# Four chained attention layers over a batch of eight images

A Trainium2 kernel in raw Bass, and a series of changes to it. Each change is traced through the code, then its result is given.

`plans()` writes five event lists; the third is repeated by `eng.Fori`, and each engine walks the same list in order. A group turns slots into scores on the tensor engine, exponentials in four `prob` slots, and values that trail through the queue `late`; GpSimd sums the probabilities into `acc`. After a group's last values, `pending` schedules its `finish` (matmuls that read `acc`), `invert` and `scale`, while convolution and normalisation pieces are placed between scores. Side pieces, `maxrow` and `finish` alternate over two PSUM side banks by their rank in `SIDE`. Semaphores order the engines, and the wait values in `program` are computed from event ranks and counts in the plan, with registers as bases in the steady turn.

## The inputs

The reference program's inputs, by name, type and shape:

~~~text
x: float32 [8, 256, 32, 32]
L0_conv_gn_scale: float32 [256]
L0_conv_gn_bias: float32 [256]
L0_conv_qkv_w: float32 [768, 256]
L0_conv_qkv_b: float32 [768]
L0_conv_proj_w: float32 [256, 256]
L0_conv_proj_b: float32 [256]
L1_conv_Wa: float32 [192, 256]
L1_conv_Wo: float32 [256, 128]
L1_conv_gamma: float32 [1]
L2_conv_gn_weight: float32 [256]
L2_conv_gn_bias: float32 [256]
L2_conv_qkv_weight: float32 [768, 256]
L2_conv_qkv_bias: float32 [768]
L2_conv_proj_weight: float32 [256, 256]
L2_conv_proj_bias: float32 [256]
L3_conv_gamma: float32 [256]
L3_conv_beta: float32 [256]
L3_conv_w_qkv: float32 [768, 256]
L3_conv_w_out: float32 [256, 256]
L3_conv_b_out: float32 [256]
~~~

## The kernel

This version passes the check below. Parts that the changes do not touch are left out, as marked.

~~~python
from contextlib import ExitStack
import concourse.bass as bass
from concourse import mybir
F32 = mybir.dt.float32
F32R = mybir.dt.float32r
BF16 = mybir.dt.bfloat16
ALU = mybir.AluOpType
ACT = mybir.ActivationFunctionType
AX_X = mybir.AxisListType.X
P = 128
B = 8
C = 256
N = 1024
T = C // P
HEADS = 8
DH = C // HEADS
HPT = P // DH
QW = 512
NQ = N // QW
KC = N // P
QT = QW // P
HC1 = 32
VC1 = C // 2
EPS = 1e-5
SCALE = float(DH) ** -0.5
SPLIT = 3 * DH
MAXROW = SPLIT
ROWS = MAXROW + 2 * HPT
SCORE_BANKS = 2
MAX_BANKS = 3
SIDE_BANKS = 2
PROB_SLOTS = 4
POOLED = 8
STEPS = {1: KC // HPT, 2: KC, 3: KC}
MAXIMA = {1: QT * NQ, 2: HPT * QT * NQ, 3: HPT * QT * NQ}
LAG = HPT
FINISH_AFTER = 4
INVERT_AFTER = 6
SCALE_AFTER = 9
SCALED = 16
LAST_PIECE = 30
COLS = {name: T * i for i, name in enumerate(
    ["gn0_scale", "gn0_bias", "bv0", "proj0_b", "gn2_scale", "gn2_bias", "bq2", "bk2", "bv2", "proj2_b",
     "gn3_scale", "gn3_bias", "proj3_b", "gamma1"])}
IDENT, MEAN8, MEAN32, ZERO = 0, P, 2 * P, 3 * P
CONST_COLS = 3 * P + T
def normalise(layer):
    return ([("stats", layer, t, i) for t in range(T) for i in range(NQ)]
            + [("norm", layer), ("side", layer, "mean"), ("power", layer)]
            + [("apply", layer, t, i) for t in range(T) for i in range(NQ)])
def split_operand(layer, m):
    return [x for i in range(NQ) for x in (("side", layer, "qk", m, i), ("stack", layer, m, i))]
def side(layer, what, n):
    return [("side", layer, what, i) for i in range(n)]
def channel_attention(first):
    if first:
        return (normalise(0) + side(0, "rows", 2) + side(0, "turn", KC // 2))
    return ([("side", 0, "gram"), ("side", 0, "keys"), [("side", 0, "logits"), ("softmax0",)]]
            + [("side", 0, x) for x in ("attv", "attb", "projb", "mix")] + side(0, "out", T * NQ))
def before_layer1():
    return split_operand(1, 0) + side(1, "v", 2)
def after_layer1(rest=True):
    more = split_operand(2, 0) + split_operand(2, 1) + side(2, "v", KC // 2)
    return side(1, "out", T * NQ) + [("save",)] + normalise(2) + (more if rest else [])
def chunks(piece):
    if piece[0] != "side":
        return 1
    return {"qk": T, "v": T, "out": 1 if piece[1] == 1 else T, "gram": KC, "keys": T, "mix": T}.get(piece[2], 1)
def cut(pieces):
    return [x for piece in pieces for x in [("begin", c) + piece[1:] for c in range(chunks(piece) - 1)] + [piece]]
def spread(first, last, pieces):
    pieces = cut(pieces)
    return [(first + (last - first) * (2 * i + 1) // (2 * len(pieces)), x) for i, x in enumerate(pieces)]
def group_sequence():
# ... lines 75 to 80 left out
    gram_to_logits, from_attv = rest0[:3], rest0[3:]
    def at(slots, pieces):
        return [*zip(slots, pieces)]
    def gap(pieces):
        return (None, None, pieces, [])
    def rows(layer, g, slot):
        return (layer, g, None, None, slot, slot)
    def layer2(prior, following):
# ... lines 89 to 103 left out
        return [(2, 1, a, [(2, 2, 8, 32, 0, 23), rows(2, 2, 27), (2, 3, 0, 8, 24, 31)]),
                (2, 2, b, [(2, 3, 8, 32, 0, 23), rows(2, 3, 27)] + ([(3, 0, 0, 8, 24, 31)] if prior else [])),
                (2, 3, spread(0, end, c), after23)]
    def layer2_begins(pieces):
        return (2, 0, pieces, [(2, 1, 0, 32, 0, 23), rows(2, 1, 27), (2, 2, 0, 8, 24, 31)])
    layer1 = [(1, 0, [], [(1, 1, 0, 8, 0, 3), rows(1, 1, 6)]), (1, 1, [], [])]
    first = ([gap([("load",)] + channel_attention(True) + rest0 + split_operand(1, 0) + side(1, "v", 2))] + layer1
             + [gap(after_layer1())] + [layer2_begins(spread(0, 20, late2))])
    second = (layer2(False, True) + [gap(out2)] + layer1 + [gap(after_layer1())]
              + [layer2_begins(spread(0, 20, late2))])
    steady = (layer2(True, True)
              + [(3, 0, spread(0, 14, late3) + spread(SCALED, end, out2),
                  [(3, 1, 8, 16, 0, 7), (1, 0, 0, 8, 8, 15), rows(1, 0, 19), (1, 1, 0, 8, 16, 23), rows(1, 1, 27),
                   (3, 1, 16, 24, 24, 31)]),
                 (1, 0, [], [(3, 1, 24, 32, 0, 7)]),
                 (1, 1, [], [rows(3, 1, 3), (3, 2, 0, 8, 0, 7)]),
                 (3, 1, at((12, 13, 14, 15, 16), out1[:T * NQ + 1])
                  + at((17, 17, 18, 18, 19, 21, 24, 28, 29, 30, 31), out1[T * NQ + 1:]),
                  [(3, 2, 8, 32, 0, 23), rows(3, 2, 27), (3, 3, 0, 8, 24, 31)]),
                 (3, 2, spread(0, 20, early2), [(3, 3, 8, 32, 0, 23), rows(3, 3, 27), (2, 0, 0, 8, 24, 31)]),
                 (3, 3, spread(0, end, side(2, "v", KC // 2)),
                  [(2, 0, 8, 32, 0, 23), rows(2, 0, 27), (2, 1, 0, 8, 24, 31)]),
                 (2, 0, spread(0, 14, late2) + spread(SCALED, end, out3),
                  [(2, 1, 8, 32, 0, 23), rows(2, 1, 27), (2, 2, 0, 8, 24, 31)])])
    end3 = [(3, 2, [], [(3, 3, 8, 32, 0, 23), rows(3, 3, 27)]), (3, 3, [], []), gap(out3)]
    last2 = (layer2(True, False)
             + [(3, 0, spread(0, 14, late3) + spread(SCALED, end, out2),
                 [(3, 1, 8, 32, 0, 23), rows(3, 1, 27), (3, 2, 0, 8, 24, 31)]),
                (3, 1, [], [(3, 2, 8, 32, 0, 23), rows(3, 2, 27), (3, 3, 0, 8, 24, 31)])] + end3)
    last3 = ([gap(normalise(3) + early3 + side(3, "v", KC // 2)),
              (3, 0, spread(0, 20, late3), [(3, 1, 0, 32, 0, 23), rows(3, 1, 27), (3, 2, 0, 8, 24, 31)]),
              (3, 1, [], [(3, 2, 8, 32, 0, 23), rows(3, 2, 27), (3, 3, 0, 8, 24, 31)])] + end3)
    return [first, second, steady, last2, last3]
RUNS = [1, 1, B - 2, 1, 1]
STEADY = 2
def flat(pieces):
    return [x for piece in pieces for x in (piece if isinstance(piece, list) else [piece])]
def plans():
    out, late, pending = [], [], []
    clock = 0
    def close(plan, pieces):
        while [x[0] for x in plan if x[0] in ("begin", "side")][-1:] == ["begin"]:
            plan += flat([pieces.pop(0)[1]])
    def advance(plan):
        x = late.pop(0)
        plan.append(x)
        if x[0] == "values" and x[3] == STEPS[x[1]] - 1:
            plan.append(("evacuate",) + x[1:3])
            pending.extend((clock + after, (kind,) + x[1:3]) for kind, after in
                           (("finish", FINISH_AFTER), ("invert", INVERT_AFTER), ("scale", SCALE_AFTER)))
    turns = group_sequence()
    for groups in turns:
        plan = []
        for at, (layer, g, pieces, maxima) in enumerate(groups):
            if layer is None:
                while late:
                    advance(plan)
                plan += [x for _, x in pending] + flat(cut(pieces))
                pending.clear()
                if at + 1 < len(groups):
                    to = groups[at + 1][:2]
                    plan += [("max",) + to + (a,) for a in range(MAXIMA[to[0]])] + [("split",) + to, ("maxrow",) + to]
                continue
            slots = STEPS[layer] * HPT
            pieces = sorted(pieces, key=lambda x: x[0])
            for slot in range(slots):
                s, j = slot // HPT, slot % HPT
                plan.append(("score", layer, g, s, j))
                late.append(("values", layer, g, s) if j == HPT - 1 else ("value", layer, g, s, j))
                turning = []
                for to_layer, to_g, start, stop, low, high in maxima:
                    if start is None:
                        if slot == low:
                            turning.append(("maxrow", to_layer, to_g))
                    elif low <= slot <= high:
                        of, n = high - low + 1, stop - start
                        plan += [("max", to_layer, to_g, start + a)
                                 for a in range(n * (slot - low) // of, n * (slot - low + 1) // of)]
                        if slot == high and stop == MAXIMA[to_layer]:
                            plan.append(("split", to_layer, to_g))
                while pending and pending[0][0] <= clock:
                    x = pending.pop(0)[1]
                    (turning if x[0] == "finish" else plan).append(x)
                while pieces and (pieces[0][0] <= slot or slot == slots - 1):
                    plan += flat([pieces.pop(0)[1]])
                if turning:
                    close(plan, pieces)
                    plan += turning
                while j == HPT - 1 and len(late) > LAG:
                    advance(plan)
                clock += 1
        events = [x for x in plan if x[0] in ("begin", "side")]
        assert all(("side",) + x[2:] in (y, ("side",) + y[2:]) for x, y in zip(events, events[1:]) if x[0] == "begin")
        out.append(plan)
    assert not late and not pending
    return out
class Events:
    def __init__(self, all_plans, events_of, weight=lambda e: 1):
        self.rank, self.events, self.weight = [], [], weight
        for plan in all_plans:
            events = [x for e in plan for x in events_of(e)]
            self.events.append(events)
            rank, n = {}, 0
            for e in events:
                n += weight(e)
# ... lines 209 to 213 left out
    def number(self, turn, e):
        return self.start[turn.n] + self.events[turn.n].index(e)
    def events_before(self, turn, here):
        return sum(turn.place[e] < turn.place[here] for e in self.events[turn.n])
    def slot(self, turn, e):
        assert self.total[STEADY] % PROB_SLOTS == 0
        return self.number(turn, e) % PROB_SLOTS
class Turn:
    def __init__(self, eng, all_plans, n, used=()):
        self.eng, self.n, self.plan = eng, n, all_plans[n]
        self.place = {}
        for i, e in enumerate(self.plan):
            self.place[e] = i
        self.base, self.used = {}, set()
        if n == STEADY:
            name = eng.engine.name
            self.values = [eng.alloc_register(f"awaited{i}_{name}") for i in range(2)]
            for i, events in enumerate(used):
                self.base[events] = eng.alloc_register(f"before{i}_{name}")
                eng.reg_mov(self.base[events], events.start[n] + events.ahead)
    def value(self, events, more):
        if self.n != STEADY:
            return events.start[self.n] + events.ahead + more
        self.used.add(events)
        assert events in self.base, events.events[self.n][:3]
        if more == 0:
            return self.base[events]
        self.values.reverse()
        self.eng.reg_add(self.values[0], self.base[events], more)
        return self.values[0]
    def before(self, events):
        return self.value(events, 0)
    def after(self, events, e, less=0):
        return self.value(events, events.rank[self.n][e] - less)
    def until(self, events, here):
        n = sum(events.weight(e) for e in events.events[self.n] if self.place[e] < self.place[here])
        return self.value(events, n)
    def last(self, events, any_of, here, at=None):
        ranks = [events.rank[self.n][e] for e in any_of
                 if e in events.rank[self.n] and self.place[at or e] < self.place[here]]
        if ranks:
            return self.value(events, max(ranks))
        prior = [self.n - 1] + ([self.n] if self.n == STEADY else [])
        back = [events.total[i] - events.rank[i][e] for i in prior for e in any_of
                if i >= 0 and e in events.rank[i]]
        return self.value(events, -min(back)) if back else None
    def steps_back(self, starts, start, n):
        i = starts.events[self.n].index(start) - n
        if i >= 0:
            return starts.events[self.n][i]
        prior = [self.n - 1] + ([self.n] if self.n == STEADY else [])
        found = {starts.events[k][i] for k in prior if k >= 0}
        assert len(found) <= 1
        return found.pop() if found else None
    def end(self):
        assert self.used == set(self.base), [x.events[self.n][:2] for x in set(self.base) - self.used]
        for events, register in self.base.items():
            self.eng.reg_add(register, register, events.total[self.n])
def build(nc, x, wqk0T, wv0, wp0T, rows0, waT1, woT1, wqkv2T, wp2T, wqkv3T, wp3T, cols, consts, scratch, out):
    PLANS = plans()
    def when(test, weight=lambda e: 1):
        return Events(PLANS, lambda e: [e] if test(e) else [], weight)
    LOADS_X = when(lambda e: e[0] == "load", lambda e: 16)
    SAVES = when(lambda e: e[0] == "save", lambda e: 16)
    RELOADS = when(lambda e: e[0] == "reload", lambda e: 16)
    STORES = when(lambda e: e[0] == "store", lambda e: 16)
    SIDE = when(lambda e: e[0] in ("side", "maxrow", "finish"))
    assert SIDE.total[STEADY] % SIDE_BANKS == 0
    def bank_of(n, e):
        return (SIDE.start[n] + SIDE.rank[n][e] - 1) % SIDE_BANKS
    class SideEvents(Events):
        def __init__(self, bank):
            by_turn = [[e for e in SIDE.events[n] if bank_of(n, e) == bank] for n in range(len(PLANS))]
            super().__init__(by_turn, lambda e: [e])
    SIDES = [SideEvents(bank) for bank in range(SIDE_BANKS)]
    MAXES = when(lambda e: e[0] == "max")
    SCORES = when(lambda e: e[0] == "score")
    VALUES = when(lambda e: e[0] == "values")
    GROUPS = when(lambda e: e[0] == "finish")
    EVACUATED = when(lambda e: e[0] == "evacuate")
    SCALES = when(lambda e: e[0] == "scale")
    INVERTS = when(lambda e: e[0] == "invert")
    SPLITS = when(lambda e: e[0] == "split")
    ROWS_PLACED = when(lambda e: e[0] == "maxrow", lambda e: 16)
    NORMS = when(lambda e: e[0] == "norm")
    SOFTMAX0 = when(lambda e: e[0] == "softmax0")
    PIECES = when(lambda e: e[0] == "side" and e[2] == "qk")
    STEP_STARTS = when(lambda e: e[0] == "score" and e[4] == 0)
    def adds(e):
        if e[0] != "values":
            return []
        _, layer, g, s = e
        tiles = range(HPT * s, HPT * (s + 1)) if layer == 1 else [s]
        return [("add", layer, g, a) for a in tiles if a and (layer == 1 or a < POOLED)]
    ADDS = Events(PLANS, adds)
    STACKED = [Events(PLANS, lambda e, s=s: [e] if e[0] == "stack" and e[-1] % 2 == s else [],
                      lambda e: 16 * (7 if e[1] == 1 else 3)) for s in range(2)]
    OWN = {"stats": 1, "norm": 1, "softmax0": 4, "split": 3, "invert": 1}
    def own_steps(e):
        if e[0] == "side":
            return 2 if e[2] == "mean" else 0
        return OWN.get(e[0], 0)
    VSTEPS = when(own_steps, own_steps)
    PSTEPS = when(lambda e: e[0] == "power", lambda e: 6 if e[1] == 0 else 3)
    ctx = ExitStack()
    with ctx:
        def sb(name, shape, dt=F32):
            return ctx.enter_context(nc.sbuf_tensor(name, shape, dt))
        def sem(name):
            return ctx.enter_context(nc.semaphore(name))
# ... lines 324 to 374 left out
        Q = sb("Q", [P, HEADS, N], F32R)
        K = sb("K", [P, HEADS, N], F32R)
# ... lines 377 to 386 left out
        psum = ctx.enter_context(nc.psum_tensor("psum", [P, 8, QW], F32))
# ... lines 388 to 425 left out
        NEEDS = {("side", 0, "gram"): ("side", 0, "turn", KC // 2 - 1), ("side", 0, "keys"): ("side", 0, "gram"),
# ... lines 427 to 430 left out
        SEMAPHORES = [
# ... lines 432 to 439 left out
        def col(name, t=None):
            a = COLS[name]
            return cols_sb[:, a:a + T] if t is None else cols_sb[:, a + t:a + t + 1]
        def image(ap, b):
            return ap[b].rearrange("(t p) n -> p t n", p=P)
        LOADS = [(wqk0_sb, wqk0T), (wv0_sb, wv0), (wp_sb[0], wp0T), (wa1_sb, waT1), (wqkv_sb[2], wqkv2T),
                 (wp_sb[2], wp2T), (wqkv_sb[3], wqkv3T), (wp_sb[3], wp3T)]
        N_LOADS = len(LOADS) + 4
        def head_rows(j):
            return slice(DH * j, DH * (j + 1))
        def filled(b, e):
            bank = bank_of(b.n, e)
            return side_fulls[bank], b.after(SIDES[bank], e)
        def taken(b, e):
            bank = bank_of(b.n, e)
            return side_frees[bank], b.after(SIDES[bank], e)
        def last_bank(b, e, here):
            at = [b.n] if e in b.place and b.place[e] < b.place[here] else [b.n - 1] + ([b.n] if b.n == STEADY else [])
            banks = {bank_of(n, e) for n in at}
            assert len(banks) == 1, (b.n, e)
            return banks.pop()
        def filled_last(b, e, here):
            bank = last_bank(b, e, here)
            return side_fulls[bank], b.last(SIDES[bank], [e], here)
        def last_finish(b, here):
            for n in [b.n] + ([b.n - 1] if b.n else []):
                found = [e for e in GROUPS.events[n] if n != b.n or b.place[e] < b.place[here]]
                if found:
                    return found[-1]
        def run(eng, program, used):
            for n in range(len(PLANS)):
                b = Turn(eng, PLANS, n, used)
                if n == STEADY:
                    with eng.Fori(n - 1, n - 1 + RUNS[n]) as number:
                        program(b, number)
                        b.end()
                else:
                    program(b, sum(RUNS[:n]) - 1)
        @block.sync
        def _(sp):
# ... lines 480 to 487 left out
            sp.dma_start(const_sb[:, :], consts).then_inc(loaded, 16)
            def program(b, number):
                for e in b.plan:
                    if e[0] == "load":
# ... lines 492 to 495 left out
                    elif e[0] == "save":
                        sp.wait_ge(*taken(b, ("side", 1, "out", T * NQ - 1)))
                        sp.dma_start(image(scratch, number + 1), xa[:, :, :]).then_inc(saved, 16)
                    elif e[0] == "reload":
# ... lines 500 to 526 left out
                    elif e[0] == "maxrow":
                        _, layer, g = e
                        sp.wait_ge(*taken(b, e))
                        if layer == 1:
                            dst = Q1[MAXROW:MAXROW + 2, g * QW:(g + 1) * QW].bitcast(F32)
# ... lines 532 to 537 left out
                    elif e[0] == "store":
                        sp.wait_ge(*taken(b, ("side", 3, "out", T * NQ - 1)))
                        sp.dma_start(image(out, number - 1), hb[:, :, :]).then_inc(stored, 16)
            run(sp, program, [NORMS, *SIDES, SCORES, PIECES, SAVES])
            sp.wait_ge(stored, STORES.ahead + 16 * B)
        @block.gpsimd
        def _(pool):
            pool.memset(K[MAXROW:ROWS, :, :].bitcast(F32), 0.0).then_inc(kones, 1)
            for j in range(HPT):
                for t in range(T):
                    pool.wait_ge(kones, 1 + 2 * (T * j + t))
                    pool.memset(K[MAXROW:MAXROW + 2 * j + 2, HPT * t + j, :].bitcast(F32), 1.0).then_inc(kones, 1)
                    pool.wait_ge(kones, 2 + 2 * (T * j + t))
                    pool.memset(K[MAXROW:MAXROW + max(2 * j, 1), HPT * t + j, :].bitcast(F32),
                                0.0 if j else 1.0).then_inc(kones, 1)
            pool.wait_ge(set_up, 5)
            def program(b, number):
                for e in b.plan:
                    if e[0] == "power":
                        pool.wait_ge(var_ready, b.after(NORMS, ("norm", e[1])))
                        layer = e[1]
                        steps = 6 if layer == 0 else 3
                        def own(ins, step):
                            ins.then_inc(pstep, 1)
                            pool.wait_ge(pstep, b.after(PSTEPS, e, steps - step))
                        own(pool.tensor_tensor(rstd[:, :], gvar[:, :], half_power[:, :], ALU.pow), 1)
                        if NORMS.start[b.n] + NORMS.rank[b.n][("norm", layer)] > 1:
                            pool.wait_ge(h_ready, b.after(NORMS, ("norm", layer), 1))
                        own(pool.tensor_tensor(ga[:, :], rstd[:, :], col(f"gn{layer}_scale"), ALU.mult), 2)
                        own(pool.tensor_tensor(shift[:, :], gm[:, :, 0], ga[:, :], ALU.mult), 3)
                        pool.tensor_tensor(gb[:, :], col(f"gn{layer}_bias"), shift[:, :],
                                           ALU.subtract).then_inc(affine_ready, 1)
                        if layer == 0:
                            pool.wait_ge(affine_ready, b.after(NORMS, ("norm", layer)))
                            own(pool.tensor_tensor(shift[:, :], mv[:, :, 0], ga[:, :], ALU.mult), 4)
                            own(pool.tensor_tensor(shift[:, :], shift[:, :], gb[:, :], ALU.add), 5)
                            own(pool.tensor_tensor(hsum[:, :], shift[:, :], n_power[:, :], ALU.mult), 6)
                    elif e[0] == "scale":
                        _, layer, g = e
                        dst = (att1 if layer == 1 else att[:, g // NQ, :])[:, (g % NQ) * QW:(g % NQ + 1) * QW]
                        pool.wait_ge(evacuated, b.last(EVACUATED, [("evacuate", layer, g)], e))
                        pool.wait_ge(inverted, b.last(INVERTS, [("invert", layer, g)], e))
                        pool.tensor_tensor(dst, dst, turned_sums[:, :, :].rearrange("p a c -> p (a c)"),
                                           ALU.mult).then_inc(group_done, 1)
                    elif e[0] == "values":
                        _, layer, g, s = e
                        slot, before = prob[VALUES.slot(b, e)], prob[VALUES.slot(b, e) - 1]
                        for add in adds(e):
                            a = add[3]
                            j = a % HPT if layer == 1 else HPT - 1
                            pool.wait_ge(exp_done, b.last(SCORES, [("score", layer, g, s, j)], e))
                            if layer == 1:
                                total, this, first = acc[:, 0, :], slot[:, j, :], slot[:, 0, :]
                            else:
                                total, this, first = acc[:, :, :], slot[:, :, :], before[:, :, :]
                            if a == 1:
                                before_this = last_finish(b, e)
                                if before_this is not None:
                                    pool.wait_ge(*filled_last(b, before_this, e))
                            else:
                                pool.wait_ge(added, b.after(ADDS, add, 1))
                            pool.tensor_tensor(total, first if a == 1 else total, this, ALU.add).then_inc(added, 1)
            run(pool, program, [NORMS, PSTEPS, SCORES, EVACUATED, *SIDES, INVERTS, ADDS])
        @block.scalar
        def _(act):
            act.wait_ge(loaded, 16 * N_LOADS)
            act.activation(ident_bf[:, :], const_sb[:, IDENT:IDENT + P], ACT.Identity).then_inc(set_up, 1)
            def program(b, number):
                for e in b.plan:
                    if e in SIDE.rank[b.n]:
                        bank = bank_of(b.n, e)
                        side_bank, side_full, side_free = side_banks[bank], side_fulls[bank], side_frees[bank]
                    if e[0] == "apply":
# ... lines 611 to 616 left out
                        if first:
                            act.wait_ge(affine_ready, b.after(NORMS, ("norm", layer)))
                        ins = act.activation(normed[layer][:, t, part], images[layer][:, t, part], ACT.Identity,
                                             bias=gb[:, t:t + 1], scale=ga[:, t:t + 1])
                        if (t, i) == (T - 1, NQ - 1):
                            ins.then_inc(h_ready, 1)
                    elif e[0] == "side":
# ... lines 624 to 636 left out
                        elif what == "qk":
                            m, i = e[3], e[4]
                            act.wait_ge(stacked[i], b.until(STACKED[i], e))
                            act.wait_ge(*filled(b, e))
                            if layer == 1:
# ... lines 642 to 657 left out
                    elif e[0] == "softmax0":
                        act.wait_ge(l0_ready, b.after(SOFTMAX0, e))
                        act.activation(l0[:, :, :], l0[:, :, :], ACT.Exp, scale=SCALE).then_inc(l0_exp, 1)
                    elif e[0] == "maxrow":
# ... lines 662 to 692 left out
        def _(dve):
# ... lines 694 to 700 left out
            def program(b, number):
                for e in b.plan:
# ... lines 703 to 706 left out
                    def own(ins):
                        steps[0] += 1
                        ins.then_inc(vstep, 1)
                        dve.wait_ge(vstep, b.after(VSTEPS, e, own_steps(e) - steps[0]))
# ... lines 711 to 740 left out
                    elif e[0] == "side":
# ... lines 742 to 770 left out
                        elif what == "out":
                            i = e[3]
                            t, part = i // NQ, slice((i % NQ) * QW, (i % NQ + 1) * QW)
                            if layer == 0 and i == 0:
                                dve.wait_ge(*taken(b, ("side", 0, "projb")))
                            if layer == 2 and i == 0:
                                dve.wait_ge(reloaded, b.after(RELOADS, ("reload",)))
# ... lines 778 to 791 left out
                            if i == T * NQ - 1:
                                dve.wait_ge(*taken(b, e))
                    elif e[0] == "max":
                        _, layer, g, a = e
                        dve.wait_ge(max_full, b.after(MAXES, e))
                        bank = max_bank[(MAXES.rank[b.n][e] - 1) % MAX_BANKS]
                        dve.tensor_reduce(maxpart[layer][:, a // NQ, a % NQ:a % NQ + 1], bank, AX_X,
                                          ALU.max).then_inc(max_free, 1)
                    elif e[0] == "split":
                        _, layer, g = e
                        n = MAXIMA[layer] // NQ
                        dve.wait_ge(max_free, b.after(MAXES, ("max", layer, g, MAXIMA[layer] - 1)))
                        own(dve.tensor_reduce(maxima[:, 0:n, 0], maxpart[layer][:, 0:n, :], AX_X, ALU.max, negate=True))
                        if ROWS_PLACED.start[b.n] + ROWS_PLACED.rank[b.n][("maxrow", layer, g)] > 16:
                            dve.wait_ge(rows_placed, b.after(ROWS_PLACED, ("maxrow", layer, g), 16))
                        own(dve.tensor_reduce(maxsplit[:, 0:n, 0], maxpart[layer][:, 0:n, :], AX_X, ALU.max,
                                              negate=True))
# ... lines 809 to 812 left out
                    elif e[0] == "invert":
# ... lines 814 to 817 left out
                        if INVERTS.start[b.n] + INVERTS.events_before(b, e):
                            dve.wait_ge(group_done, b.until(SCALES, e))
                        dve.transpose(turned_sums[:, :, :].rearrange("p a c -> p (a c)"),
                                      side_banks[bank]).then_inc(side_frees[bank], 1)
                        dve.wait_ge(side_frees[bank], b.last(SIDES[bank], [finished], e))
                        own(dve.reciprocal(inverse[:, :], turned_sums[:, :, 0]))
                        dve.transpose(turned_sums[:, :, :],
# ... lines 825 to 828 left out
        def _(pe):
# ... lines 830 to 839 left out
            def program(b, number):
                for e in b.plan:
# ... lines 842 to 850 left out
                    if piece in SIDE.rank[b.n] and chunk == 0 and (e[0] != "finish" or e[1] == 1 or POOLED == KC):
                        pe.wait_ge(side_frees[bank], b.after(SIDES[bank], piece, 1))
                    if piece in NEEDS and chunk == 0:
                        pe.wait_ge(*taken(b, NEEDS[piece]))
                    if piece[0] == "side":
                        layer, what = piece[1], piece[2]
                        def share(parts):
                            parts = list(parts)
                            n = chunks(piece)
                            return parts[chunk * len(parts) // n:(chunk + 1) * len(parts) // n]
                        if what == "mean":
                            pe.wait_ge(moments_ready, b.after(NORMS, ("norm", layer)))
                            mean = MEAN8 if layer == 0 else MEAN32
                            ins = pe.matmul(side_bank[:, 0:2 * T], const_sb[:, mean:mean + P],
                                            mv[:, :, :].rearrange("p t s -> p (t s)"), start=True, stop=True)
                        elif what == "rows":
                            pe.wait_ge(h_ready, b.after(NORMS, ("norm", 0)))
                            if e[3] == 0:
                                pe.wait_ge(pstep, b.after(PSTEPS, ("power", 0)))
                                for t in range(T):
                                    ins = pe.matmul(side_bank[0:1, t * P:(t + 1) * P], hsum[:, t:t + 1], ident,
                                                    start=True, stop=True)
                            else:
                                for t in range(T):
                                    pe.matmul(side_bank[0:1, 0:C], hsum[:, t:t + 1], wqk0_sb[:, t, C:2 * C],
                                              start=(t == 0), stop=False)
                                ins = pe.matmul(side_bank[0:1, 0:C], count_n[:, :], rows0_sb[:, C:2 * C],
                                                start=False, stop=True)
                        elif what == "turn":
                            for a in range(2):
                                for t in range(T):
                                    kt = 2 * piece[3] + a
                                    ins = pe.transpose(side_bank[:, a * C + t * P:a * C + (t + 1) * P],
                                                       ha[:, t, kt * P:(kt + 1) * P], ident)
# ... lines 885 to 906 left out
                        elif what == "attv":
                            pe.wait_ge(l0T_ready, b.after(SOFTMAX0, ("softmax0",)))
                            pe.sem_inc(turned, 1)
                            for t in range(T):
# ... lines 911 to 932 left out
                        elif what == "qk":
# ... lines 934 to 939 left out
                            else:
                                if m == 0 and i == 0 and chunk == 0:
                                    pe.wait_ge(h_ready, b.after(NORMS, ("norm", layer)))
                                o = (m % 2) * C + (m // 2) * P
                                for t in share(range(T)):
# ... lines 945 to 955 left out
                        elif what == "out":
                            i = piece[3]
                            ot, part = i // NQ, slice((i % NQ) * QW, (i % NQ + 1) * QW)
                            if layer != 0 and i == 0 and chunk == 0:
                                g = NQ - 1 if layer == 1 else T * NQ - 1
                                pe.wait_ge(group_done, b.last(SCALES, [("scale", layer, g)], e))
                            if layer == 1:
                                ins = pe.matmul(side_bank, wo1_sb[:, ot * P:(ot + 1) * P], att1[:, part],
# ... lines 964 to 971 left out
                    elif e[0] == "max":
                        _, layer, g, a = e
                        r = MAXES.rank[b.n][e]
                        if r > MAX_BANKS:
                            pe.wait_ge(max_free, b.after(MAXES, e, MAX_BANKS))
                        elif MAXES.start[b.n]:
                            pe.wait_ge(max_free, b.before(MAXES))
                        half = slice((a % NQ) * QW, (a % NQ + 1) * QW)
                        if a == 0 and (layer == 1 and g == 0 or layer != 1 and g % NQ == 0):
                            ms = [0] if layer == 1 else [g // NQ * 2, g // NQ * 2 + 1]
                            for i in range(2):
                                pe.wait_ge(stacked[i], b.last(STACKED[i], [("stack", layer, m, i) for m in ms], e))
                        if layer == 1:
                            q = (g * QT + a // NQ) * P
# ... lines 986 to 993 left out
                    elif e[0] == "maxrow":
                        _, layer, g = e
                        pe.wait_ge(maxsplit_ready, b.after(SPLITS, ("split", layer, g)))
                        w = 1 if layer == 1 else HPT
                        for qt in range(QT):
# ... lines 999 to 1002 left out
                    elif e[0] == "score":
                        _, layer, g, s, j = e
                        r = SCORES.rank[b.n][e]
                        if r > SCORE_BANKS:
                            pe.wait_ge(exp_done, b.after(SCORES, e, SCORE_BANKS))
                        elif SCORES.start[b.n]:
                            pe.wait_ge(exp_done, b.before(SCORES))
                        if s == 0 and j == 0:
                            pe.wait_ge(rows_placed, b.last(ROWS_PLACED, [("maxrow", layer, g)], e))
                        if layer == 1:
                            kt = HPT * s + j
# ... lines 1014 to 1020 left out
                    elif e[0] in ("value", "values"):
# ... lines 1022 to 1024 left out
                        if s == 0 and j == 0 and EVACUATED.start[b.n] + EVACUATED.events_before(b, e):
                            pe.wait_ge(evacuated, b.until(EVACUATED, e))
                        if s == 0 and j == 0:
                            values = ("side", layer, "v", 1 if layer == 1 else KC // 2 - 1)
                            if values in SIDE.rank[b.n] and b.place[values] < b.place[e]:
                                pe.wait_ge(*taken(b, values))
                        pe.wait_ge(exp_done, b.last(SCORES, [("score", layer, g, s, j)], e))
                        if layer == 1:
                            kt = HPT * s + j
# ... lines 1034 to 1044 left out
                                    for j in range(HPT):
                                        ins = pe.matmul(side_bank[head_rows(j), :], ones[:, :], tiles[:, j, :],
                                                        start=(own == POOLED), stop=False, tile_position=(0, DH * j))
                                ins.then_inc(prob_used, KC - POOLED)
                            elif layer == 1 or s < POOLED:
                                ins.then_inc(prob_used, 1)
                    elif e[0] == "finish":
                        _, layer, g = e
                        add = ("add", layer, g, (KC if layer == 1 else POOLED) - 1)
                        at = ("values", layer, g, STEPS[1] - 1 if layer == 1 else POOLED - 1)
                        pe.wait_ge(added, b.last(ADDS, [add], e, at))
                        for j in range(HPT):
                            ins = pe.matmul(side_bank[head_rows(j), :], ones[:, :], acc[:, 0 if layer == 1 else j, :],
                                            start=(layer == 1 or POOLED == KC), stop=True, tile_position=(0, DH * j))
                        ins.then_inc(side_full, 1)
            run(pe, program, [ROWS_PLACED, *SIDES, NORMS, PSTEPS, SOFTMAX0, EVACUATED, SCALES, MAXES, *STACKED, SPLITS, SCORES, ADDS])
def kernel(**inputs):
    import numpy as np
    import concourse.bacc as bacc
    from concourse.bass_utils import run_bass_kernel_spmd
    a = {k: np.asarray(v) for k, v in inputs.items()}
    def column(v):
        return v.reshape(T, P).T
    def beside(v):
        return v.reshape(T, HPT, DH, -1).transpose(0, 2, 1, 3).reshape(v.shape)
    def qkv(w):
        return np.concatenate([beside(w[:C]), beside(w[C:2 * C]), w[2 * C:]]).T
    cols = [a["L0_conv_gn_scale"], a["L0_conv_gn_bias"], a["L0_conv_qkv_b"][2 * C:], a["L0_conv_proj_b"],
            a["L2_conv_gn_weight"], a["L2_conv_gn_bias"], beside(a["L2_conv_qkv_bias"][:C]),
            beside(a["L2_conv_qkv_bias"][C:2 * C]), a["L2_conv_qkv_bias"][2 * C:], a["L2_conv_proj_bias"],
            a["L3_conv_gamma"], a["L3_conv_beta"], a["L3_conv_b_out"], np.broadcast_to(a["L1_conv_gamma"], (C,))]
    consts = np.zeros((P, CONST_COLS), np.float32)
    for i in range(P):
        consts[i, IDENT + i] = 1.0
        for at, width in ((MEAN8, C // 32), (MEAN32, C // 8)):
            consts[i, at + i // width * width:at + (i // width + 1) * width] = 1.0 / width
    arrays = {
        "x": a["x"].reshape(B, C, N),
        "wqk0T": a["L0_conv_qkv_w"][:2 * C].T, "wv0": a["L0_conv_qkv_w"][2 * C:], "wp0T": a["L0_conv_proj_w"].T,
        "rows0": a["L0_conv_qkv_b"][:2 * C].reshape(1, 2 * C),
        "waT1": a["L1_conv_Wa"].T, "woT1": a["L1_conv_Wo"].T,
        "wqkv2T": qkv(a["L2_conv_qkv_weight"]), "wp2T": a["L2_conv_proj_weight"].T,
        "wqkv3T": qkv(a["L3_conv_w_qkv"]), "wp3T": a["L3_conv_w_out"].T,
        "cols": np.concatenate([column(v) for v in cols], axis=1), "consts": consts,
    }
    arrays = {k: np.ascontiguousarray(v) for k, v in arrays.items()}
    nc = bacc.Bacc("TRN2", target_bir_lowering=False, num_devices=1)
    args = {k: nc.dram_tensor(f"in_{k}", v.shape, F32, kind="ExternalInput").ap() for k, v in arrays.items()}
    scratch = nc.dram_tensor("scratch", (B, C, N), F32, kind="Internal").ap()
    out = nc.dram_tensor("out_0", (B, C, N), F32, kind="ExternalOutput").ap()
    build(nc, **args, scratch=scratch, out=out)
    r = run_bass_kernel_spmd(nc, [{f"in_{k}": v for k, v in arrays.items()}], core_ids=[0])
    return r.results[0]["out_0"].reshape(B, C, 32, 32)
~~~

## The check

Each version is built for the chip and then run in the instruction-level simulator with its race detector on. The run must end, and the outputs must be finite and agree with the reference within bounds. A version can fail by a data race (a PSUM bank conflict among them), a semaphore race, a deadlock, NaN or inf, wrong values, a read of memory that it has not written, or a refusal by the build. The simulator fills memory that was never written with NaN and refuses most reads of bytes that still belong to an earlier tile.

## Change 1, to the kernel above

~~~diff
--- before.py
+++ after.py
@@ -189,7 +189,7 @@
                 if turning:
                     close(plan, pieces)
                     plan += turning
-                while j == HPT - 1 and len(late) > LAG:
+                while s % 2 == 0 and j == HPT - 1 and len(late) > LAG:
                     advance(plan)
                 clock += 1
         events = [x for x in plan if x[0] in ("begin", "side")]
~~~

The change lets `advance` drain `late` inside a group only at the end of even steps, so values events are placed two steps at a time. Two things are to be checked: whether the values of the step four back precede each score step that refills their `prob` slot, and whether each group's `finish` precedes the next group's first add into `acc`.

Step `s` ends in slot 4s+3, and a drain leaves `LAG` = 4 entries, one step. In a 32-slot group, steps 0 and 1 now drain at slot 11, 2 and 3 at 19, 4 and 5 at 27, 6 and 7 at slot 3 of the next group or in a gap. The refilling steps start at 16, 20, 24, 28 and then at the next group's 0, 4, 8, 12, each after the drain it needs. In the steady turn (3, 0)'s steps 6 and 7 drain in (1, 0), before (1, 1) refills them; (1, 0) drains at (1, 1) slot 3, before (3, 1); (1, 1) drains at (3, 1) slot 3, before steps 2 and 3 at 8 and 12.

The last step is 7 or 1, both odd, so it drains at the next group's slot 3, where `FINISH_AFTER = 4` puts `finish` at slot 7, or in a gap, which emits `pending` after it. Layers 2 and 3 first add in step 1, at slot 11. Layer 1 adds in step 0, which drains only after its group's slot 7: at the next group's slot 3 or in the gap. Hence `last_finish` finds the `finish`, and GpSimd waits for its fill.

Verdict: it passes the check.

Result: the version passed the check.

## Change 2, to the kernel above

~~~diff
--- before.py
+++ after.py
@@ -117,8 +117,8 @@
                    (3, 1, 16, 24, 24, 31)]),
                  (1, 0, [], [(3, 1, 24, 32, 0, 7)]),
                  (1, 1, [], [rows(3, 1, 3), (3, 2, 0, 8, 0, 7)]),
-                 (3, 1, at((12, 13, 14, 15, 16), out1[:T * NQ + 1])
-                  + at((17, 17, 18, 18, 19, 21, 24, 28, 29, 30, 31), out1[T * NQ + 1:]),
+                 (3, 1, at((16, 17, 18, 19, 20), out1[:T * NQ + 1])
+                  + at((20, 20, 21, 21, 22, 24, 27, 29, 30, 31, 31), out1[T * NQ + 1:]),
                   [(3, 2, 8, 32, 0, 23), rows(3, 2, 27), (3, 3, 0, 8, 24, 31)]),
                  (3, 2, spread(0, 20, early2), [(3, 3, 8, 32, 0, 23), rows(3, 3, 27), (2, 0, 0, 8, 24, 31)]),
                  (3, 3, spread(0, end, side(2, "v", KC // 2)),
~~~

The change moves the layer 1 output, save and layer 2 normalisation pieces, except the last `apply`, to later slots of group (3, 1) in the steady turn. Two things are to be checked: whether the order of side events around `mean` and the `maxrow` at slot 27 keeps the `bank_of` results consistent, and whether the last `apply` of layer 2 precedes the first `early2` piece that reads `normed[2]`.

`SIDE` counts only `side`, `maxrow` and `finish`. In group (3, 1) these were `finish` of (1, 1) at slot 7, four outputs at 12 to 15, `mean` at 21 and `maxrow` at 27. By `after_layer1` and `normalise`, the new lists put the outputs at 16 to 19, `save` at 20, `stats` at 20, 20, 21, 21, `norm` at 22, `mean` at 24, `power` at 27 and `apply` at 29, 30, 31, 31. The sequence is still `finish`, four outputs, `mean`, `maxrow`, so every rank, and with it every `bank_of`, is the same number. `scale` of (1, 1) falls at slot 3 + 9 = 12, ahead of the first output.

The last `apply` has slot 31, the final slot of (3, 1), while `early2` is spread over (3, 2) from its slot 0, later in every engine's list. The scalar engine posts `h_ready` on the `apply` with `(T - 1, NQ - 1)`, and the first `qk` chunk of layer 2 waits for `h_ready` at `b.after(NORMS, ("norm", layer))`. The read of `normed[2]` therefore follows the last write.

Verdict: it passes the check.

Result: the version passed the check.

## Change 3, to the kernel above

~~~diff
--- before.py
+++ after.py
@@ -186,11 +186,11 @@
                     (turning if x[0] == "finish" else plan).append(x)
                 while pieces and (pieces[0][0] <= slot or slot == slots - 1):
                     plan += flat([pieces.pop(0)[1]])
+                while j == HPT - 1 and len(late) > LAG:
+                    advance(plan)
                 if turning:
                     close(plan, pieces)
                     plan += turning
-                while j == HPT - 1 and len(late) > LAG:
-                    advance(plan)
                 clock += 1
         events = [x for x in plan if x[0] in ("begin", "side")]
         assert all(("side",) + x[2:] in (y, ("side",) + y[2:]) for x, y in zip(events, events[1:]) if x[0] == "begin")
@@ -866,7 +866,6 @@
                         elif what == "rows":
                             pe.wait_ge(h_ready, b.after(NORMS, ("norm", 0)))
                             if e[3] == 0:
-                                pe.wait_ge(pstep, b.after(PSTEPS, ("power", 0)))
                                 for t in range(T):
                                     ins = pe.matmul(side_bank[0:1, t * P:(t + 1) * P], hsum[:, t:t + 1], ident,
                                                     start=True, stop=True)
@@ -1057,7 +1056,7 @@
                             ins = pe.matmul(side_bank[head_rows(j), :], ones[:, :], acc[:, 0 if layer == 1 else j, :],
                                             start=(layer == 1 or POOLED == KC), stop=True, tile_position=(0, DH * j))
                         ins.then_inc(side_full, 1)
-            run(pe, program, [ROWS_PLACED, *SIDES, NORMS, PSTEPS, SOFTMAX0, EVACUATED, SCALES, MAXES, *STACKED, SPLITS, SCORES, ADDS])
+            run(pe, program, [ROWS_PLACED, *SIDES, NORMS, SOFTMAX0, EVACUATED, SCALES, MAXES, *STACKED, SPLITS, SCORES, ADDS])
 def kernel(**inputs):
     import numpy as np
     import concourse.bacc as bacc
~~~

The change drains `late` before appending `turning` rather than after it, and drops the tensor engine's `pstep` wait in `rows` together with `PSTEPS` from its `run` list. Two things are to be checked: whether the remaining `h_ready` wait orders the last write of `hsum` before the matmuls that read it, and whether each `finish` reads `acc` before the next group's first add overwrites it.

For layer 0, GpSimd's `power` writes `gb` and posts `affine_ready`, and only then runs steps 4, 5 and 6; step 6 writes `hsum` and posts `pstep`. The scalar engine's `apply` waits for `affine_ready`, and its last one posts `h_ready`. The wait that remains in `rows` therefore reaches back to `gb`, three GpSimd instructions before `hsum`. GpSimd's own wait on `pstep` holds no other engine. The matmul with `hsum[:, t:t + 1]` as an operand is unordered against that write and can read it unfinished: a data race.

In the first turn `finish` of (1, 0) is due at clock 11 + 4 = 15, slot 7 of (1, 1). The drain now runs first there and places `("values", 1, 1, 0)`, whose `a == 1` add overwrites `acc` while `last_finish` returns `None`. That is a second fault. It is met later: the add waits for the tenth score's exponential, and the tensor engine takes `rows`, in the opening gap, before any score. The Trainium skill's page "TensorE: Matmul & The Clock Gate" states that matmuls start in program order.

Verdict: it fails with a data race.

Result: the version failed with a data race.

~~~text
RaceCondition: Single-core race (core 0)
READ(hsum) without proper synchronization with prior op WRITE(hsum) which is Pool instruction #29, but this READ is only synchronized with Pool instructions through #26.
Prior Instruction I-563 :  PL TensorTensor wait:S[pstep]>=5 out=[dt.float32@hsum_set:[[2, 128], [1, 2]]] in=[dt.float32@shift_set:[[2, 128], [1, 2]], dt.float32@n_power_set:[[2, 128], [1, 2]]] op=AluOpType.mult  update:S[pstep]++1
Current Instruction I-7780 :  PE Matmult wait:S[h_ready]>=1 out=[dt.float32@psum_set+3584:[[4096, 1], [1, 128]]] in=[dt.float32@const_sb_set:[[386, 128], [1, 128]], dt.float32@hsum_set:[[2, 128], [1, 1]]] start_tensor_calc=True stop_tensor_calc=True tile_size=(128, 32) tile_position=(0, 0) 
~~~

## Change 4, on top of change 2

~~~diff
--- before.py
+++ after.py
@@ -157,6 +157,9 @@
         for at, (layer, g, pieces, maxima) in enumerate(groups):
             if layer is None:
                 while late:
+                    if late[0][0] == "value" and late[0][3:] == (0, 0):
+                        plan += [x for _, x in pending]
+                        pending.clear()
                     advance(plan)
                 plan += [x for _, x in pending] + flat(cut(pieces))
                 pending.clear()
@@ -189,7 +192,7 @@
                 if turning:
                     close(plan, pieces)
                     plan += turning
-                while j == HPT - 1 and len(late) > LAG:
+                while s % 2 == 0 and j == HPT - 1 and len(late) > LAG:
                     advance(plan)
                 clock += 1
         events = [x for x in plan if x[0] in ("begin", "side")]
~~~

The change drains `late` in groups only on even steps, and makes a gap emit `pending` before it advances a group's step 0 value. Two things are to be checked: whether the values that read a `prob` slot precede the score step that refills it, across group and turn boundaries too, and whether every `finish` precedes the following group's first add into `acc`.

With drains after steps 0, 2, 4 and 6, a 32-slot group places values 0 and 1 at slot 11, 2 and 3 at 19, 4 and 5 at 27, and leaves 6 and 7 in `late`. Steps 4 to 7 refill those `prob` slots from 16, 20, 24 and 28. The first three turns end in (2, 0) and carry steps 6 and 7 over; the next turn's (2, 1) drains them at slot 3, and its steps 2 and 3 refill them from 8 and 12. Layer 1's two steps drain at the following group's slot 3 or in a gap, before the steps four later that refill their slots; (3, 0)'s steps 6 and 7 drain at (1, 0) slot 3, before (1, 1) refills them. The steady turn carries two steps in and two out, 68 per trip, a multiple of `PROB_SLOTS`.

`FINISH_AFTER = 4` after the drain at slot 3 gives slot 7. The first add of layers 2 and 3 is in step 1, at slot 11. That of (1, 0) drains in (1, 1) slot 3, after slot 7 of (1, 0). `finish` of (1, 0) stands in (1, 1) slot 7, and (1, 1)'s adds drain later, at (3, 1) slot 3 or in a gap; in a gap the new lines emit its `invert` and `scale` once, then `clear()`, and (1, 1)'s adds follow. So each group's first add comes after the `finish` of the group before it.

Verdict: it passes the check.

Result: the version passed the check.
